# A change to a kernel

A Trainium2 kernel in Tile. Each change is traced through the code before it is run; then its result is given, and at the end why.

## The kernel

This version passes the check below.

~~~python
from contextlib import ExitStack
import concourse.bass as bass
import concourse.tile as tile
from concourse import mybir
from concourse._compat import with_exitstack
from concourse.masks import make_identity
F32 = mybir.dt.float32
AF = mybir.ActivationFunctionType
ALU = mybir.AluOpType
PSUM = bass.MemoryType.PSUM
P = 128
HALF = 512
BLK = 256
STEPS = 5
EPS = 1e-5
SQ = 32
NSQ = P // SQ
W3A, W3B, W4A, W4B, W5A, W5B, U3, U5, WG = range(9)
B3, B4, B5, BU3, BU5 = range(5)
EARLY = (
    ("=p3", "p3"),
    ("=p2", "p2"),
    ("a3", "q3", "+", "q4"),
    ("a9", "p3", "+", "a3"),
    ("a10", "p2", "-", "a3"),
    ("a1", "q1", "-", "q3"),
    ("a7", "p3", "-", "a1"),
    ("a2", "q1", "+", "q2"),
    ("a8", "p2", "+", "a2"),
    ("a4", "q1", "+", "q4"),
    ("=q4", "q4"),
    ("a13", "p4", "+", "a9"),
)
LATE = (
    ("a6 a5", "p23", "+", "q23"),
    ("a15", "p1", "+", "a8"),
    ("a18", "p4", "+", "a15"),
    ("a16", "a18", "-", "a2"),
    ("a17", "a16", "+", "a1"),
    ("=p1", "p1"),
    ("=p4", "p4"),
    ("a19", "q4", "+", "a18"),
    ("a14", "p1", "-", "a7"),
    ("a11", "q2", "+", "a3"),
    ("a12", "a13", "+", "a10"),
)
FORM = {a: i for i, a in enumerate(" ".join(f[0] for f in EARLY + LATE).split())}
PRODUCTS = (
    ("T", "=p3", 1, 0),
    ("U", "=p2", 1, 1),
    ("V", "a9", 2, 0),
    ("W", "a10", 2, 1),
    ("X", "a3", 3, 0),
    ("R", "a7", 1, 0),
    ("S", "a8", 1, 1),
    ("D1", "a4", 4, 0),
    ("D2", "=q4", 4, 0),
    ("O", "a13", 3, 0),
    ("Y", "a1", 1, 0),
    ("Z", "a2", 1, 1),
    ("M", "a5", 2, 0),
    ("N", "a6", 2, 1),
    ("J", "a16", 4, 0),
    ("K", "a17", 1, 0),
    ("L", "a18", 1, 1),
    ("A1", "=p1", 3, 0),
    ("A2", "=p4", 3, 0),
    ("F", "a19", 4, 0),
    ("H", "a14", 1, 0),
    ("I", "a15", 1, 1),
    ("E", "a11", 2, 0),
    ("G", "=q4", 2, 1),
    ("B", "a12", 1, 0),
    ("C", "=p4", 1, 1),
)
RIGHT = {p[0]: i for i, p in enumerate(PRODUCTS)}
OPENS = {"T": 1, "V": 2, "X": 3, "D1": 4, "J": 4, "F": 4}
RIGHT_SUMS = (
    ("N", "R24", "-", "R14"),
    ("Z", "R21", "-", "R24"),
    ("T", "R31", "-", "R34"),
    ("B", "R32", "+", "R33"),
    ("G", "R44", "-", "R34"),
    ("S", "N", "-", "R21"),
    ("t0", "R13", "+", "R14"),
    ("J", "R12", "+", "t0"),
    ("t1", "R23", "+", "R24"),
    ("K", "J", "-", "t1"),
    ("H", "t1", "-", "t0"),
    ("t2", "R31", "+", "R33"),
    ("R", "H", "-", "t2"),
    ("Y", "R", "-", "R12"),
    ("t3", "R12", "+", "R32"),
    ("M", "t3", "-", "R42"),
    ("t4", "K", "+", "B"),
    ("W", "t4", "-", "R22"),
    ("O", "R42", "-", "t4"),
    ("U", "W", "+", "R21"),
    ("X", "W", "m", "R34"),
    ("V", "O", "-", "R34"),
    ("A2", "R41", "-", "O"),
    ("F", "O", "+", "R43"),
    ("L", "t1", "-", "F"),
    ("I", "R14", "-", "L"),
    ("t5", "t1", "-", "R44"),
    ("C", "R43", "-", "t5"),
    ("t6", "R11", "+", "S"),
    ("D1", "t6", "-", "R"),
    ("D2", "A2", "-", "D1"),
)
SINGLES = (("A1", 0, 0), ("E", 1, 1))
ANY, BLOCK, HOLD = range(3)
FREE = (7, 10, 17, 24)
PLAIN = ((0, 0), (1, 1), (0, 1), (1, 0))
UNITS = ((1, 0), (1, 1), (0, 0), (0, 1))
@with_exitstack
def tile_two_gnn_layers(
    ctx: ExitStack,
    tc: tile.TileContext,
    x: bass.AP,
    adjT: bass.AP,
    weights: bass.AP,
    biases: bass.AP,
    gbias: bass.AP,
    out: bass.AP,
):
    nc = tc.nc
    pin = tc.keep_in_program_order
    B, N, D = x.shape
    NC = N // P
    NH = N // HALF
    CH = HALF // P
    NB = N // BLK
    SB = BLK // P
    pairs = B // 2
    const = ctx.enter_context(tc.tile_pool(name="const", bufs=1))
    pre = ctx.enter_context(tc.tile_pool(name="pre", bufs=4))
    nat = ctx.enter_context(tc.tile_pool(name="nat", bufs=4))
    flip = ctx.enter_context(tc.tile_pool(name="flip", bufs=2))
    tr = ctx.enter_context(tc.tile_pool(name="tr", bufs=6))
    agg = ctx.enter_context(tc.tile_pool(name="agg", bufs=1))
    work = ctx.enter_context(tc.tile_pool(name="work", bufs=4))
    small = ctx.enter_context(tc.tile_pool(name="small", bufs=2))
    dram = ctx.enter_context(tc.tile_pool(name="dram", bufs=1, space=bass.MemoryType.DRAM))
    ps_m = ctx.enter_context(tc.tile_pool(name="ps_m", bufs=1, space=PSUM))
    ps_g = ctx.enter_context(tc.tile_pool(name="ps_g", bufs=4, space=PSUM))
    def dma(out, in_):
        pin(nc.sync.dma_start(out=out, in_=in_))
    def by_slots(ap):
        return ap.rearrange("(p c) d -> p c d", c=NC)
    def load_x(b, parts=1):
        xt = pre.tile([P, NC, D], F32, tag="xt", name=f"xt_{b}")
        for k in range(parts):
            cs = bass.ts(k, NC // parts)
            dma(xt[:, cs], by_slots(x[b])[:, cs])
        return xt
    right_op = const.tile([P, len(PRODUCTS), SB, BLK], F32, tag="right", name="right_op")
    forms = const.tile([P, len(FORM), SB, D], F32, tag="forms", name="forms")
    raw = [[None] * NH for _ in range(NB)]
    def load_adj(i, g):
        if g == 0:
            t = nat.tile([P, N], F32, tag="hN", name=f"raw_{i}")
        else:
            first = len(FORM) - (NB - i) * 2 * SB
            t = forms[:, first : first + 2 * SB].rearrange("p s j d -> p (s j d)")
        raw[i][g] = t.rearrange("p (c n) -> p c n", c=SB)
        dma(raw[i][g], adjT[:, bass.ts(i, SB), bass.ts(g, HALF)])
    xts = {0: load_x(0, 2)}
    load_adj(0, 0)
    xts[1] = load_x(1)
    for g in range(NH):
        for i in range(NB):
            if (i, g) != (0, 0):
                load_adj(i, g)
    for b in range(2, 4):
        xts[b] = load_x(b)
    for name, i, j in SINGLES:
        dma(right_op[:, RIGHT[name]], adjT[:, bass.ts(i, SB), bass.ts(j, BLK)])
    gb = const.tile([P, D], F32, tag="gb", name="gb")
    dma(gb, gbias.to_broadcast([P, D]))
    w_sb = const.tile([P, 9, D], F32, tag="w", name="w_sb")
    dma(w_sb, weights)
    b_sb = const.tile([P, 5], F32, tag="b", name="b_sb")
    dma(b_sb, biases)
    mhalf = const.tile([P, NC], F32, tag="mhalf", name="mhalf")
    pin(nc.gpsimd.memset(mhalf, -0.5))
    ident = const.tile([P, P], F32, tag="ident", name="ident")
    make_identity(nc, ident)
    between = {}
    def adj_sums(first, last):
        def operand(name):
            if name in RIGHT:
                return right_op[:, RIGHT[name]]
            if name in between:
                return between[name]
            i, j = int(name[1]) - 1, int(name[2]) - 1
            return raw[i][j // 2][:, :, bass.ts(j % 2, BLK)]
        for dst, a, op, b in RIGHT_SUMS[first:last]:
            if dst not in RIGHT:
                tag = "rz"[len(between) % 2]
                t = work.tile([P, HALF], F32, tag=tag, name=f"between_{dst}")
                between[dst] = t.rearrange("p (c n) -> p c n", c=SB)
            o = operand(dst)
            if op == "+":
                pin(nc.vector.tensor_add(o, operand(a), operand(b)))
            elif op == "-":
                pin(nc.vector.tensor_sub(o, operand(a), operand(b)))
            else:
                pin(
                    nc.vector.scalar_tensor_tensor(
                        o, operand(a), -1.0, operand(b), ALU.mult, ALU.subtract
                    )
                )
    bsum = const.tile([P, 3], F32, tag="bsum", name="bsum")
    def weight_sums():
        for wa, wb in ((W3A, W3B), (W4A, W4B), (W5A, W5B)):
            pin(nc.vector.tensor_add(w_sb[:, wa, :], w_sb[:, wa, :], w_sb[:, wb, :]))
        pin(nc.vector.tensor_sub(w_sb[:, W3A, :], w_sb[:, W3A, :], w_sb[:, W4A, :]))
        for i, (ba, bb) in enumerate(((B3, BU3), (B4, BU3), (B5, BU5))):
            pin(nc.vector.tensor_add(bsum[:, i : i + 1], b_sb[:, ba : ba + 1], b_sb[:, bb : bb + 1]))
    def normalize(dst, src, nm, then, in_halves=False):
        stats, mv, ve, rstd, nmr = {}, {}, {}, {}, {}
        every, first, second = range(NC), range(CH), range(CH, NC)
        def statistics(i, cs):
            if i not in stats:
                stats[i] = small.tile([P, NC, 6], F32, tag="stats", name=f"stats_{nm}{i}")
            for c in cs:
                pin(nc.vector.bn_stats(stats[i][:, c, :], src[i][:, c, :]))
        def scales(i, cs=every):
            if i not in mv:
                mv[i] = small.tile([P, NC, 2], F32, tag="mv", name=f"mv_{nm}{i}")
                ve[i] = small.tile([P, NC], F32, tag="ve", name=f"ve_{nm}{i}")
                rstd[i] = small.tile([P, NC], F32, tag="rstd", name=f"rstd_{nm}{i}")
                nmr[i] = small.tile([P, NC], F32, tag="nmr", name=f"nmr_{nm}{i}")
            for c in cs:
                pin(nc.vector.bn_aggr(mv[i][:, c, :], stats[i][:, c, :]))
            part = slice(cs[0], cs[-1] + 1)
            pin(nc.vector.tensor_scalar_add(ve[i][:, part], mv[i][:, part, 1], EPS))
            pin(nc.gpsimd.tensor_tensor(rstd[i][:, part], ve[i][:, part], mhalf[:, part], ALU.pow))
        def shift(i, cs=every):
            part = slice(cs[0], cs[-1] + 1)
            pin(
                nc.vector.scalar_tensor_tensor(
                    nmr[i][:, part], mv[i][:, part, 0], -1.0, rstd[i][:, part], ALU.mult, ALU.mult
                )
            )
        def relu(i, cs=every):
            for c in cs:
                pin(
                    nc.scalar.activation(
                        dst[i][:, :, c, :],
                        src[i][:, c, :].rearrange("p (a e) -> p a e", e=SQ),
                        AF.Relu,
                        bias=nmr[i][:, c : c + 1],
                        scale=rstd[i][:, c : c + 1],
                    )
                )
        yield ANY
        if in_halves:
            for cs in (first, second):
                statistics(0, cs)
                scales(0, cs)
            shift(0, first)
            relu(0, first)
            statistics(1, first)
            shift(0, second)
            relu(0, second)
            statistics(1, second)
            scales(1)
            shift(1)
            relu(1)
            then(0)
            then(1)
            return
        statistics(0, first)
        yield ANY
        statistics(0, second)
        yield ANY
        scales(0)
        yield ANY
        statistics(1, first)
        yield ANY
        shift(0)
        relu(0, first)
        statistics(1, second)
        yield ANY
        relu(0, second)
        then(0)
        scales(1)
        yield ANY
        shift(1)
        relu(1, first)
        yield ANY
        relu(1, second)
        then(1)
    def make_forms(hN, which):
        def operand(name):
            names = name.split()
            if names[0] in FORM:
                f = forms[:, FORM[names[0]] : FORM[names[0]] + len(names)]
                return f.rearrange("p i s (a e) -> p a (i s) e", e=SQ)
            h, first, last = hN["pq".index(name[0])], int(name[1]), int(name[-1])
            return h[:, :, (first - 1) * SB : last * SB, :]
        def piece(form):
            def run():
                o = operand(form[0])
                if len(form) == 2:
                    pin(nc.scalar.copy(o, operand(form[1])))
                elif form[2] == "+":
                    pin(nc.vector.tensor_add(o, operand(form[1]), operand(form[3])))
                else:
                    pin(nc.vector.tensor_sub(o, operand(form[1]), operand(form[3])))
            return run
        return [piece(f) for f in which]
    def aggregate(hN, nm, place, spare=False):
        banks = {}
        late = make_forms(hN, LATE)
        def halves(bank):
            return banks[bank].rearrange("p (h n) -> p h n", h=2)
        def multiply(k):
            name, form, bank, half = PRODUCTS[k]
            opens = OPENS.get(name)
            if opens:
                if spare and opens < 3:
                    banks[bank] = ps_g.tile([P, HALF], F32, tag="pg", name=f"b{name}_{nm}")
                else:
                    banks[bank] = ps_m.tile([P, HALF], F32, tag=f"b{bank}", name=f"b{name}_{nm}")
            for c in range(SB):
                pin(
                    nc.tensor.matmul(
                        halves(bank)[:, half],
                        forms[:, FORM[form], c, :],
                        right_op[:, RIGHT[name], c, :],
                        start=bool(opens) and c == 0,
                        stop=c == SB - 1,
                        skip_group_check=True,
                    )
                )
        def pair_of(bank, name):
            t = agg.tile([P, 2, BLK], F32, tag="tap", name=f"{name}_{nm}", bufs=4)
            pin(nc.scalar.copy(t, halves(bank)))
            return t
        def one_of(bank, name):
            t = agg.tile([P, BLK], F32, tag=name, name=f"{name}_{nm}")
            pin(nc.scalar.copy(t, halves(bank)[:, 0]))
            return t
        def scratch(name):
            return agg.tile([P, BLK], F32, tag=name, name=f"{name}_{nm}")
        def add(o, a, b):
            pin(nc.vector.tensor_add(o, a, b))
        def sub(o, a, b):
            pin(nc.vector.tensor_sub(o, a, b))
        def both(t):
            return t.unsqueeze(1).to_broadcast([P, 2, BLK])
        mT, m, v = [], {}, {}
        def blocks(i):
            return mT[i].rearrange("p (j n) -> p j n", j=NB)
        def outputs():
            for i in range(2):
                mT.append(agg.tile([P, N], F32, tag="mT", name=f"mT_{nm}_{i}", bufs=2))
                for j in range(NB):
                    m["PQ"[i] + str(j + 1)] = blocks(i)[:, j]
                m["PQ"[i]] = mT[i].rearrange("p (g h n) -> p g h n", g=2, h=2)[:, :, 1, :]
        def follow(n):
            if n == 2:
                v["tu"] = pair_of(1, "tu")
            elif n == 4:
                v["vw"] = pair_of(2, "vw")
            elif n == 5:
                v["x"] = one_of(3, "x")
            elif n == 6:
                outputs()
                v["c"] = scratch("c")
                add(v["c"], v["vw"][:, 0], v["vw"][:, 1])
            elif n == 7:
                v["rs"] = pair_of(1, "rs")
                add(m["P1"], v["tu"][:, 0], v["tu"][:, 1])
                sub(m["P1"], m["P1"], v["c"])
            elif n == 10:
                v["g"] = one_of(3, "g")
            elif n == 11:
                sub(m["Q1"], halves(4)[:, 0], v["rs"][:, 0])
                sub(m["Q1"], m["Q1"], v["rs"][:, 1])
            elif n == 12:
                v["yz"] = pair_of(1, "yz")
                v["o"] = scratch("o")
                sub(v["o"], v["g"], v["c"])
            elif n == 14:
                v["mn"] = pair_of(2, "mn")
                add(m["Q"], v["yz"], both(v["x"]))
            elif n == 15:
                v["j"] = one_of(4, "j")
            elif n == 16:
                v["f"] = scratch("f")
                add(v["f"], v["mn"][:, 0], v["mn"][:, 1])
                sub(v["f"], v["f"], v["x"])
            elif n == 17:
                v["kl"] = pair_of(1, "kl")
                add(m["Q1"], m["Q1"], v["f"])
                sub(m["P3"], v["j"], v["o"])
            elif n == 19:
                add(m["Q3"], v["kl"][:, 0], v["kl"][:, 1])
                sub(m["Q3"], m["Q3"], v["j"])
            elif n == 20:
                sub(m["Q3"], m["Q3"], v["f"])
                add(m["P1"], halves(3)[:, 0], m["P1"])
            elif n == 22:
                v["hi"] = pair_of(1, "hi")
                add(m["Q3"], halves(4)[:, 0], m["Q3"])
            elif n == 24:
                sub(m["P3"], m["P3"], v["hi"][:, 0])
                sub(m["P3"], m["P3"], v["hi"][:, 1])
            elif n == 25:
                sub(m["Q"], halves(2), m["Q"])
            elif n == 26:
                add(m["P"], halves(1), both(v["o"]))
        for k in range(len(PRODUCTS)):
            multiply(k)
            follow(k + 1)
            if k < len(late):
                late[k]()
            place(k + 1)
        return mT
    def aggregate_plainly(hN, nm, place):
        mT = [agg.tile([P, N], F32, tag="mT", name=f"mT_{nm}_{i}", bufs=2) for i in range(2)]
        k = 0
        for g in range(NH):
            for i in range(2):
                bank = ps_g.tile([P, HALF], F32, tag="pg", name=f"pq_{nm}_{i}_{g}")
                for c in range(NC):
                    pin(
                        nc.tensor.matmul(
                            bank,
                            hN[i][:, c, :],
                            raw[c // SB][g][:, c % SB],
                            start=c == 0,
                            stop=c == NC - 1,
                        )
                    )
                    if c == CH - 1:
                        k += 1
                        place(k)
                pin(nc.scalar.copy(mT[i][:, bass.ts(g, HALF)], bank))
                k += 1
                place(k)
        return mT
    def scratch_for(kind, nm):
        scratch = dram.tile([P, N], F32, tag=f"{kind}_{nm}", name=f"{kind}_{nm}")
        return scratch, scratch.rearrange("(a y) (k f) -> k y a f", a=NSQ, k=NSQ)
    def by_blocks(hN, k):
        return hN[bass.ts(k, SQ)].rearrange("y a j e -> y a (j e)")
    def natural_tile(nm, tag="hN"):
        return nat.tile([P, NSQ, NC, SQ], F32, tag=tag, name=f"{tag}_{nm}")
    def squares_of_half(sq, g):
        return sq[:, :, bass.ts(g, CH), :].rearrange("p k j e -> p j k e")
    def transposed_half(hT, g):
        return hT[:, bass.ts(g, HALF)].rearrange("p (j k e) -> p j k e", j=CH, k=NSQ)
    def natural_from(hT, nm):
        stored = {}
        for i in (1, 0):
            sq = flip.tile([P, NSQ, NC, SQ], F32, tag="sq", name=f"sq_{nm}_{i}")
            for g in range(NH):
                pin(nc.vector.transpose(squares_of_half(sq, g), transposed_half(hT[i], g)))
            scratch, stored[i] = scratch_for("fn", f"{nm}_{i}")
            dma(scratch, sq.rearrange("p k j e -> p (k j e)"))
        hN = {}
        for i in (1, 0):
            hN[i] = natural_tile(f"{nm}_{i}")
            for k in range(NSQ):
                dma(by_blocks(hN[i], k), stored[i][k])
        return [hN[0], hN[1]]
    def transposed_from(scratch, nm):
        sq = flip.tile([P, NSQ, NC, SQ], F32, tag="sq", name=f"sqt_{nm}")
        dma(sq.rearrange("p k j e -> p (k j e)"), scratch)
        hT = tr.tile([P, N], F32, tag="hT", name=f"hT_{nm}")
        def squares(g):
            return lambda: pin(nc.vector.transpose(transposed_half(hT, g), squares_of_half(sq, g)))
        return hT, [squares(g) for g in range(NH)]
    parked = {}
    x1s = {}
    begun = set()
    fixed = {}
    todo = []
    background = {"gen": None, "kind": None}
    def proceed():
        background["kind"] = next(background["gen"], None)
    def put(k, *pieces):
        fixed.setdefault(k, []).extend(pieces)
    def place(k):
        for piece in fixed.pop(k, ()):
            piece()
        if k in FREE or k in ("r1", "r3", "z2"):
            if todo and k in (10, 17, 24, "z2"):
                todo.pop(0)()
            elif background["kind"] == ANY:
                proceed()
    def prelude(pair, kept=None):
        both = (2 * pair, 2 * pair + 1)
        for b in both:
            if b not in xts:
                xts[b] = load_x(b)
        xt = [xts.pop(b) for b in both]
        yield ANY
        yield ANY
        while pair % 2 == 0 and pair > 2 and pair - 2 not in begun:
            yield HOLD
        h0 = [natural_tile(f"a{b}", "hP") for b in both]
        if kept is not None:
            slots = [h.rearrange("p a j e -> p (a j e)").rearrange("p (j d) -> p j d", d=D) for h in h0]
            h0 = [s.rearrange("p j (a e) -> p a j e", e=SQ) for s in slots]
        def add_bias(i):
            for c in range(NC):
                pin(nc.gpsimd.tensor_add(xt[i][:, c, :], xt[i][:, c, :], gb))
        yield from normalize(h0, xt, f"a{pair}", add_bias, in_halves=pair == 0)
        background["h"] = h0
        yield BLOCK
        if kept is not None:
            aT = aggregate_plainly(slots, f"a{pair}", place)
        else:
            aT = aggregate(h0, f"a{pair}", background["place"], spare=True)
        for i, g in PLAIN:
            yield ANY
            pt = ps_g.tile([P, CH, D], F32, tag="pg", name=f"po_{both[i]}_{g}")
            for j in range(CH):
                pin(
                    nc.tensor.matmul(
                        pt[:, j, :],
                        aT[i][:, bass.ts(g * CH + j, P)],
                        w_sb[:, WG, :],
                        start=True,
                        stop=True,
                    )
                )
            half = xt[i][:, bass.ts(g, CH), :]
            pin(nc.vector.tensor_add(half, pt, half))
        for i, b in enumerate(both):
            x1s[b] = dram.tile([P, NC, D], F32, tag=f"x1d_{b}", name=f"x1d_{b}")
        hN = [natural_tile(f"b{b}", "hP") for b in both]
        parked[pair] = []
        def park(i):
            scratch, blocks = scratch_for("ft", f"{both[i]}")
            for k in range(NSQ):
                dma(blocks[k], by_blocks(hN[i], k))
            dma(x1s[both[i]], xt[i])
            parked[pair].append((scratch, blocks))
        yield from normalize(hN, xt, f"b{pair}", park)
        if kept is not None:
            kept[pair] = hN
    def preludes(first):
        for pair in range(first, pairs):
            yield from prelude(pair)
    def gates(mT, hT, nm):
        def view(t, u):
            return t[u[0]][:, bass.ts(u[1], HALF)]
        def add(bank, w, moving, start, stop):
            pin(
                nc.tensor.matmul(
                    bank, w_sb[:, w, :], moving, start=start, stop=stop, skip_group_check=True
                )
            )
        banks, rh, z = {}, {}, {}
        for k, u in enumerate(UNITS):
            tag = f"{nm}_{u[0]}{u[1]}"
            pg = ps_g.tile([P, HALF], F32, tag="pg", name=f"pr_{tag}")
            add(pg, W4A, view(mT, u), True, False)
            add(pg, U3, view(hT, u), False, True)
            r = work.tile([P, HALF], F32, tag="r", name=f"r_{tag}")
            pin(nc.scalar.activation(r, pg, AF.Sigmoid, bias=bsum[:, 1:2]))
            pin(nc.vector.tensor_mul(r, r, view(hT, u)))
            banks[u], rh[u] = pg, r
            place(f"r{k}")
        for k, u in enumerate(UNITS):
            add(banks[u], W3A, view(mT, u), False, True)
            t = work.tile([P, HALF], F32, tag="z", name=f"z_{nm}_{u[0]}{u[1]}")
            pin(nc.scalar.activation(t, banks[u], AF.Sigmoid, bias=bsum[:, 0:1]))
            z[u] = t
            place(f"z{k}")
        for u in UNITS:
            tag = f"{nm}_{u[0]}{u[1]}"
            pg = ps_g.tile([P, HALF], F32, tag="pg", name=f"pv_{tag}")
            add(pg, W5A, view(mT, u), True, False)
            add(pg, U5, rh[u], False, True)
            hv = work.tile([P, HALF], F32, tag="hv", name=f"hv_{tag}", bufs=3)
            pin(nc.scalar.activation(hv, pg, AF.Tanh, bias=bsum[:, 2:3]))
            h = view(hT, u)
            pin(nc.vector.tensor_sub(hv, hv, h))
            pin(nc.vector.tensor_mul(hv, hv, z[u]))
            pin(nc.vector.tensor_add(h, h, hv))
    state = {}
    def begin(i, pair, hN):
        state[i] = {"pair": pair, "step": 0, "hN": hN}
    def transposes(i, pair):
        both = {k: transposed_from(parked[pair][k][0], f"{2 * pair + k}") for k in (1, 0)}
        state[i]["next hT"] = [both[k][0] for k in range(2)]
        return both[1][1] + both[0][1]
    GATE_PLACES = ("r0", "r0", "r0", "r1", "r2", "r3", "z0", "z0", "z1", "z2", "z2", "z3")
    def step(i):
        st = state[i]
        pair, n = st["pair"], st["step"]
        nm = f"{pair}_{n}"
        if n == 0:
            st["hT"] = st.pop("next hT")
        hT = st["hT"]
        last = n == STEPS - 1
        final = last and pair == pairs - 1
        follower = pair + 2
        new = None
        if last and follower < pairs:
            for k, piece in zip(("r0", "r1", "r2", "r3"), transposes(i, follower)):
                put(k, piece)
            new = [natural_tile(f"{follower}_{k}", "hP") for k in range(2)]
            for k in (1, 0):
                for q in range(NSQ):
                    dma(by_blocks(new[k], q), parked[follower][k][1][q])
        if final:
            st["x1"] = [load_x1(2 * pair + k) for k in range(2)]
        mT = aggregate(st["hN"], nm, place)
        begun.add(pair)
        if background["kind"] == HOLD:
            proceed()
        other = state[1 - i]
        block = background["kind"] == BLOCK
        following = background["h"] if block else other["hN"] if other["pair"] is not None else None
        if following is not None:
            for k, piece in zip(GATE_PLACES, make_forms(following, EARLY)):
                put(k, piece)
        gates(mT, hT, nm)
        if final:
            finish(pair, hT)
            st["pair"] = None
            return
        for piece in fixed.pop("layout", ()):
            piece()
        hN = natural_from(hT, nm)
        st["step"] += 1
        st["hN"] = hN
        if last:
            for k in range(2):
                todo.extend(output(2 * pair + k, hN[k]))
            if new is not None:
                nxt = st["next hT"]
                begin(i, follower, new)
                state[i]["next hT"] = nxt
            else:
                st["pair"] = None
        if block:
            ops = dict(zip(range(14, 26), make_forms(other["hN"], EARLY)))
            background["place"] = lambda k: ops[k]() if k in ops else None
            proceed()
            for k in range(1, 5):
                put(k, proceed)
    def load_x1(b):
        x1 = pre.tile([P, NC, D], F32, tag="xt", name=f"x1_{b}")
        dma(x1, x1s[b])
        return x1
    def finish(pair, hT):
        x1 = state[pair % 2]["x1"]
        banks = {}
        for k, (i, g) in enumerate(UNITS):
            banks[i, g] = ps_m.tile([P, CH, D], F32, tag=f"b{k + 1}", name=f"pf_{i}_{g}")
            half = x1[i][:, bass.ts(g, CH), :]
            pin(
                nc.tensor.matmul(
                    banks[i, g], ident, half, start=True, stop=False, skip_group_check=True
                )
            )
        for i, g in UNITS:
            for j in range(CH):
                pin(
                    nc.tensor.matmul(
                        banks[i, g][:, j, :],
                        hT[i][:, bass.ts(g * CH + j, P)],
                        ident,
                        start=False,
                        stop=True,
                        skip_group_check=True,
                    )
                )
            half = x1[i][:, bass.ts(g, CH), :]
            pin(nc.scalar.copy(half, banks[i, g]))
            dma(by_slots(out[2 * pair + i])[:, bass.ts(g, CH)], half)
    def output(b, h):
        x1 = load_x1(b)
        def piece(g):
            def run():
                js = bass.ts(g, CH)
                part = x1[:, js, :].rearrange("p j (a e) -> p a j e", e=SQ)
                pin(nc.vector.tensor_add(part, part, h[:, :, js, :]))
                if g == NH - 1:
                    dma(by_slots(out[b]), x1)
            return run
        return [piece(g) for g in range(NH)]
    kept = {}
    one, two = prelude(0, kept), prelude(1, kept)
    def run(gen, n=1):
        for _ in range(n):
            next(gen, None)
    def later(gen, n=1):
        return lambda: run(gen, n)
    run(one, 4)
    put(1, lambda: adj_sums(0, 5))
    put(2, lambda: adj_sums(5, 10))
    put(3, lambda: adj_sums(10, 15))
    put(4, later(two, 5))
    put(5, later(two, 2))
    put(6, later(two, 2))
    put(7, later(two, 2), lambda: adj_sums(15, 19))
    put(8, lambda: adj_sums(19, 23))
    run(one)
    def begin_first():
        begin(0, 0, kept[0])
        early = make_forms(kept[0], EARLY)
        for piece in early[:4]:
            piece()
        put(7, *early[4:8])
        put(8, *early[8:])
        squares = transposes(0, 0)
        put(4, squares[0], squares[1])
        put(5, squares[2], squares[3])
    put(1, later(one, 4))
    put(2, later(one, 2))
    put(3, later(one, 2))
    put(4, later(one, 2), lambda: adj_sums(23, 27))
    put(5, later(one, 2), lambda: adj_sums(27, len(RIGHT_SUMS)))
    put(6, begin_first)
    run(two)
    weight_sums()
    def begin_second():
        begin(1, 1, kept[1])
        put("layout", *transposes(1, 1))
        background["gen"] = preludes(2)
        proceed()
    for k in range(1, 5):
        put(k, later(two))
    for k in range(6, 22, 2):
        put(k, later(two))
    put(22, begin_second)
    state[1] = {"pair": None}
    step(0)
    step(1)
    while any(st["pair"] is not None for st in state.values()):
        for i in range(2):
            if state[i]["pair"] is not None:
                step(i)
    for piece in todo:
        piece()
def kernel(**inputs):
    import numpy as np
    import concourse.bacc as bacc
    from concourse.bass_utils import run_bass_kernel_spmd
    def at(name):
        return np.asarray(inputs[name])
    B, N, D = at("x").shape
    nch = N // P
    adj = at("adj").reshape(P, nch, P, nch)
    mats = []
    for name in ("L1_gnn_w3_w", "L1_gnn_w4_w", "L1_gnn_w5_w"):
        w = at(name)
        mats += [w[:, :D].T, w[:, D:].T]
    mats += [at("L1_gnn_u3_w").T, at("L1_gnn_u5_w").T, at("L0_gnn_weight")]
    cols = [at(f"L1_gnn_{n}_b") for n in ("w3", "w4", "w5", "u3", "u5")]
    laid = {
        "x": at("x"),
        "adjT": adj.transpose(2, 3, 1, 0).reshape(P, nch, N),
        "weights": np.stack(mats, axis=1),
        "biases": np.stack(cols, axis=1),
        "gbias": at("L0_gnn_bias").reshape(1, D),
    }
    nc = bacc.Bacc("TRN2", target_bir_lowering=False, num_devices=1)
    arrays, args = {}, []
    for name, a in laid.items():
        a = np.ascontiguousarray(a)
        arrays[f"in_{name}_dram"] = a
        args.append(nc.dram_tensor(f"in_{name}_dram", a.shape, mybir.dt.from_np(a.dtype), kind="ExternalInput").ap())
    args.append(nc.dram_tensor("out_0_dram", (B, N, D), F32, kind="ExternalOutput").ap())
    with tile.TileContext(nc) as tc:
        tile_two_gnn_layers(tc, *args)
    r = run_bass_kernel_spmd(nc, [arrays], core_ids=[0])
    return r.results[0]["out_0_dram"]
~~~

## The check

Each version is built for the chip and then run in the instruction-level simulator with its race detector on. The run must end, and the outputs must be finite and agree with the reference within bounds. A version can fail by a data race, a semaphore race, a deadlock, NaN or inf, wrong values, a read of memory that it has not written, or a refusal by the build. The simulator fills memory that was never written with NaN and refuses most reads of bytes that still belong to an earlier tile. Tile gives a tile its slot at its first write; tiles of one tag take their slots in the order in which the code first writes them, while other ready work may be reordered; a deadlock over slots is found when the kernel is built. The race detector takes semaphore waits and drains, with what follows from them, as order. Queue order serves between TensorE's matmuls and transposes, except in the row-tile case below; on another engine it does not order a compute instruction's write after an earlier compute instruction's read, whatever the distance. It also counts as data races, when nothing orders them, two engines on one PSUM bank and 32-partition quadrant, reads included; two matmuls from different row tiles of one tiling mode into one bank and quadrant; and two Pool instructions in which different Q7 cores both read or both write the same 16 partitions, the cores being counted from each operand's start partition. A wait on an engine's compute instruction covers its earlier compute instructions. Most reads of SBUF or PSUM bytes last written under another tensor's name are refused, padding included.

## Change 1, to the kernel above

~~~diff
--- before.py
+++ after.py
@@ -164,7 +164,10 @@
             first = len(FORM) - (NB - i) * 2 * SB
             t = forms[:, first : first + 2 * SB].rearrange("p s j d -> p (s j d)")
         raw[i][g] = t.rearrange("p (c n) -> p c n", c=SB)
-        dma(raw[i][g], adjT[:, bass.ts(i, SB), bass.ts(g, HALF)])
+        parts = SB if (i, g) == (0, 0) else 1
+        for k in range(parts):
+            cs = bass.ts(k, SB // parts)
+            dma(raw[i][g][:, cs], adjT[:, bass.ts(i, SB), bass.ts(g, HALF)][:, cs])
     xts = {0: load_x(0, 2)}
     load_adj(0, 0)
     xts[1] = load_x(1)
@@ -269,8 +272,6 @@
             scales(1)
             shift(1)
             relu(1)
-            then(0)
-            then(1)
             return
         statistics(0, first)
         yield ANY
@@ -285,8 +286,8 @@
         statistics(1, second)
         yield ANY
         relu(0, second)
+        scales(1)
         then(0)
-        scales(1)
         yield ANY
         shift(1)
         relu(1, first)
@@ -340,8 +341,8 @@
             t = agg.tile([P, 2, BLK], F32, tag="tap", name=f"{name}_{nm}", bufs=4)
             pin(nc.scalar.copy(t, halves(bank)))
             return t
-        def one_of(bank, name):
-            t = agg.tile([P, BLK], F32, tag=name, name=f"{name}_{nm}")
+        def one_of(bank, name, tag=None):
+            t = agg.tile([P, BLK], F32, tag=tag or name, name=f"{name}_{nm}")
             pin(nc.scalar.copy(t, halves(bank)[:, 0]))
             return t
         def scratch(name):
@@ -378,8 +379,10 @@
                 sub(m["P1"], m["P1"], v["c"])
             elif n == 10:
                 v["g"] = one_of(3, "g")
+            elif n == 9:
+                v["d"] = one_of(4, "d", "j")
             elif n == 11:
-                sub(m["Q1"], halves(4)[:, 0], v["rs"][:, 0])
+                sub(m["Q1"], v["d"], v["rs"][:, 0])
                 sub(m["Q1"], m["Q1"], v["rs"][:, 1])
             elif n == 12:
                 v["yz"] = pair_of(1, "yz")
@@ -477,6 +480,7 @@
             return lambda: pin(nc.vector.transpose(transposed_half(hT, g), squares_of_half(sq, g)))
         return hT, [squares(g) for g in range(NH)]
     parked = {}
+    bias_of = {}
     x1s = {}
     begun = set()
     fixed = {}
@@ -511,7 +515,10 @@
         def add_bias(i):
             for c in range(NC):
                 pin(nc.gpsimd.tensor_add(xt[i][:, c, :], xt[i][:, c, :], gb))
-        yield from normalize(h0, xt, f"a{pair}", add_bias, in_halves=pair == 0)
+        if kept is not None:
+            bias_of[pair] = lambda: [add_bias(i) for i in range(2)]
+        then = add_bias if kept is None else lambda i: None
+        yield from normalize(h0, xt, f"a{pair}", then, in_halves=pair == 0)
         background["h"] = h0
         yield BLOCK
         if kept is not None:
@@ -616,6 +623,8 @@
             st["x1"] = [load_x1(2 * pair + k) for k in range(2)]
         mT = aggregate(st["hN"], nm, place)
         begun.add(pair)
+        if last and not final:
+            st["x1"] = [load_x1(2 * pair + k) for k in range(2)]
         if background["kind"] == HOLD:
             proceed()
         other = state[1 - i]
@@ -636,7 +645,7 @@
         st["hN"] = hN
         if last:
             for k in range(2):
-                todo.extend(output(2 * pair + k, hN[k]))
+                todo.extend(output(2 * pair + k, st["x1"][k], hN[k]))
             if new is not None:
                 nxt = st["next hT"]
                 begin(i, follower, new)
@@ -679,8 +688,7 @@
             half = x1[i][:, bass.ts(g, CH), :]
             pin(nc.scalar.copy(half, banks[i, g]))
             dma(by_slots(out[2 * pair + i])[:, bass.ts(g, CH)], half)
-    def output(b, h):
-        x1 = load_x1(b)
+    def output(b, x1, h):
         def piece(g):
             def run():
                 js = bass.ts(g, CH)
@@ -703,9 +711,9 @@
     put(3, lambda: adj_sums(10, 15))
     put(4, later(two, 5))
     put(5, later(two, 2))
-    put(6, later(two, 2))
+    put(6, later(two, 2), lambda: bias_of[0]())
     put(7, later(two, 2), lambda: adj_sums(15, 19))
-    put(8, lambda: adj_sums(19, 23))
+    put(8, lambda: adj_sums(19, 23), lambda: bias_of[1]())
     run(one)
     def begin_first():
         begin(0, 0, kept[0])
~~~

### Trace

1. The diff, hunk by hunk.
- `load_adj`: the (0, 0) load becomes two DMAs over the c axis of `raw[0][0]`.
- `normalize`, halves path: the `then` calls go. In the other path, `scales(1)` now precedes `then(0)`.
- `one_of` takes a tag. At n == 9 `v["d"]` copies bank 4 into tag `j`, and n == 11 reads `v["d"]`.
- `bias_of`: for pairs 0 and 1 the Pool bias adds run at places 6 and 8 of the first plain aggregate.
- `step`: on a last, non-final step, two `load_x1` (pool `pre`, tag `xt`, 4 slots) now come after `aggregate` and before `gates`. `output` takes that tile instead of loading it after `natural_from`.

2. Split load: `parts` is SB = 2, so cs is 0:1 and then 1:2. Both sides are [P, 1, 512]. The two DMAs cover the whole tile, and every later reader uses the same tile name. Nothing is left unwritten.

3. Bank 4 copy: D1 is product 8 and D2 is product 9, both into half 0. `follow(9)` comes right after D2, so the sum is complete. Tag `j` has one slot. `d` is last read at n == 11, and `j` is first written at n == 15. In the next aggregate, `d` is written after the previous `j`'s last read at n == 19. Both are [P, BLK], and the ScalarE read of PSUM is legal. Closed by `v["j"] = one_of(4, "j")` at 15.

4. Is `bias_of` filled before use? `run(one, 4)` passes two ANY yields, registers pair 0, and ends at BLOCK. Place 4 runs `later(two, 5)`, which registers pair 1 before place 8.
Could the bias precede pair 1's statistics or relu in program order? Its yields are 2 + 8 ANY and then BLOCK as the 11th. The calls at 4, 5, 6 and 7 total 5+2+2+2 = 11, so all relus are written before place 8. Pair 0's relus all precede BLOCK. The aggregate's places run to 8 (2 × 2 × 2), so both bias calls fire before the PLAIN adds read `xt`. The values are preserved.

5. `scales(1)` before `then(0)`: `small` has two buffers per tag, and indices 0 and 1 take one each. `stats[1]` is filled by then. The Pool pow simply moves ahead of the bias adds. No fault.

6. The `xt` slots need counting. Program order is pinned by `dma`, so a load on sync that waits for a slot cannot wait for a release that depends on a later sync DMA. The question is how many `xt` tiles with accesses still to come exist at the new load point.

7. Yields of a background prelude: 2 ANY (tiles loaded at the first), 8 in normalize, BLOCK (11th), 4 PLAIN, and 8 in the second normalize, 23 in all. The next resume parks the second tile and loads the next pair's `xt`. Steps are s0 (pair 0, n 0), s1 (pair 1, n 0), and so on; s8 and s9 are the last steps of pairs 0 and 1.

8. The trips by hand.
- s0: `begin_second` at 22 gives yield 1, 24 gives 2, and r1, r3, z2 give 3 to 5.
- s1: yields 6 to 11, with BLOCK reached at r3.
- s2: `block` is true, and the end of the step gives 12.
- s3: puts 1 to 4 give 13 to 16, then seven places give 17 to 23.
- s4: place 7 parks pair 2 and loads pair 3 (its yield 1); the others reach 7.
- s5: places 7, 10, 17 and 24 reach 11, BLOCK, before the check. The end gives 12.
- s6: 13 to 23.
- s7: place 7 parks pair 3 and calls `load_x` for pair 4, if it exists. Place 10 gives its second yield. Place 17 meets `while pair % 2 == 0 and pair > 2 and pair - 2 not in begun` and holds.

9. Does pair 4 exist? B is not printed. The HOLD condition can be true only for an even pair above 2, so this code serves at least five pairs. With exactly four pairs, the prelude tiles would be absent and the count below would fit.

10. s8: live are xt_8 and xt_9 (held, since pair 2 is not begun) plus the two new x1_0 and x1_1. Pairs 2 and 3 were parked. Four of four slots are taken, which fits. `todo` then gets four pieces: b0 g0, b0 g1 with its out DMA, b1 g0, b1 g1 with its out DMA.

11. s9: in `aggregate`, `place(10)`, `place(17)` and `place(24)` pop three pieces. x1_0 is finished. x1_1 still lacks `piece(1)`, whose `dma(by_slots(out[b]), x1)` comes only at place "z2" in `gates`. The new line `if last and not final: st["x1"] = [load_x1(...)]` stands before `gates`. The load of x1_2 takes x1_0's slot. The load of x1_3 finds xt_8, xt_9, x1_1 and x1_2.

12. Can any of those be released first? xt_8 and xt_9 stay on HOLD: `begun` gains 2 only in s10, after its aggregate, and the park DMAs come later still. x1_2 is read only by its output pieces in s10. x1_1 needs the out DMA at z2 of s9, issued on sync after the x1_3 load in pinned order. So the load waits for a slot whose release sits behind it on its own queue. Before the change the loads came after `gates`, when z2 had popped the fourth piece; then two slots were free.

13. Remaining place: `st["x1"]` is read in `todo.extend` before `begin` replaces the state dictionary, so the handle is valid. The `final` branch is untouched.

14. Weighing: splits, bias move, bank 4 copy and reordering all close. The fifth concurrent `xt` tile at s9 is met on every schedule, given at least five pairs. The forecast is a slot deadlock on tag `xt`, found at build; the one uncertainty is the unprinted B.

Verdict before the run: it deadlocks (chance of passing: 7 in 100).

### Result

The version deadlocked.

~~~text
DeadlockException: Deadlock detected!
Tile x1_3_3409 (needed by I-3410, InstDMACopy from kernel.py::148) is waiting for a slot of tag 'xt' of pool 'pre' (bufs=4); all of that tag's slots are held by x1_1_3165, x1_2_3407, xt_8_2849, xt_9_2851.
Tile j_2_0_3591 (needed by I-3592, InstTensorCopy from kernel.py::346) is waiting for a slot of tag 'j' of pool 'agg' (bufs=1); all of that tag's slots are held by d_2_0_3561.
Tile bF_2_0_3612 (needed by I-3613, InstMatmult from kernel.py::331) is waiting for a slot of tag 'b4' of pool 'ps_m' (bufs=1); all of that tag's slots are held by bJ_2_0_3588.
If the tiles on a line above must be live at the same time, raise bufs= for their tag or give some of them another tag.
  line 784, in kernel: with tile.TileContext(nc) as tc:
~~~

## Trying a fix

Steps 11 and 12 found this: x1_3 meets x1_1, x1_2, xt_8 and xt_9 in four slots. The `j_2_0` and `bF_2_0` lines follow from the stall. Loading after `gates` puts z2's release of x1_1 first and still precedes `natural_from`.

~~~diff
--- before.py
+++ after.py
@@ -624,6 +624,4 @@
         mT = aggregate(st["hN"], nm, place)
         begun.add(pair)
-        if last and not final:
-            st["x1"] = [load_x1(2 * pair + k) for k in range(2)]
         if background["kind"] == HOLD:
             proceed()
@@ -635,4 +633,6 @@
                 put(k, piece)
         gates(mT, hT, nm)
+        if last and not final:
+            st["x1"] = [load_x1(2 * pair + k) for k in range(2)]
         if final:
             finish(pair, hT)
~~~

After s9's `gates`, places 10, 17, 24 and z2 have popped all four pieces, so both output DMAs precede the loads on sync. Two held tiles plus two new ones make four. The tile order of `xt` is then that of the passing kernel, and only the order against the `natural_from` DMAs differs. The remaining risk is a fault hidden by the deadlock, in the bank 4 copy or the moved bias adds; both closed in the trace. Chance of passing: 88 in 100.

The patched version passed the check.

The run confirms the forecast: the slot deadlock is gone and no hidden fault showed, though the patched version was not run on a chip. The patch cures the fault for the check, since the output piece at z2 is now issued before the loads. In program order the loads no longer stand before `gates`, but they still stand before `natural_from`. Place "z3", inside `gates`, is an untested alternative.

## Why change 1 failed

The deciding rule is that a load waiting for a slot must not stand ahead of the release of that slot, or of work that the release needs, on a queue kept in program order. The check's slot rule and `pin` in `dma` give it. Before the change, `output` called `load_x1` after `natural_from`, so the piece popped at "z2" had already issued the DMA that lets the slot go.

On a chip. The build stops while the instructions are being ordered, so no program exists and nothing reaches a chip.

The trace in hindsight. The forecast was right, and steps 11 and 12 decided it. Recounting the prelude agrees with steps 7 and 8: 23 yields, BLOCK as the 11th, and HOLD met at place 17 of s7.

Step 9 inferred five pairs from the HOLD condition, because the batch size is not printed; the tiles of pair 4 in the message settle it. The trace did not foresee the waits on `j` and `b4`, which follow from the stuck load. The patched version passed with the bank 4 copy and the moved bias adds in place, as steps 3 and 4 expected.

To carry over. When a load into a pooled tag moves earlier on a queue kept in program order, list the tag's live tiles at the new point, paused background work included, and check that no needed release stands behind the load on that queue or depends on work that does.
